# Pool setup and statistics ordering, a per-image gather scratch, and matmul-carried release counts in the hand-synchronised metaformer kernel

A Trainium2 kernel in raw Bass, reviewed for correctness before it was run.

## The reference

~~~python
import numpy as np
import jax
import jax.numpy as jnp
def _softmax(x, axis=-1):
    return jax.nn.softmax(x, axis=axis)
def _gelu(x):
    return jax.nn.gelu(x, approximate=True)
def _silu(x):
    return jax.nn.silu(x)
def _sigmoid(x):
    return jax.nn.sigmoid(x)
def _layernorm(x, axis=-1, eps=1e-5):
    m = jnp.mean(x, axis=axis, keepdims=True)
    v = jnp.var(x, axis=axis, keepdims=True)
    return (x - m) / jnp.sqrt(v + eps)
def _scatter_add(tgt, idx, src, axis=0):
    return tgt.at[idx].add(src)
def _segment_sum(src, seg, n):
    return jax.ops.segment_sum(src, seg, n)
kernel_name = 'mk_metaformer_d1_conv_nchw128_2e8c0a'
def setup_inputs(seed: int = 0):
    np.random.seed(seed)
    _w = jnp.asarray
    def _rec_inputs():
        import jax
        import jax.numpy as jnp
        _gk = jax.random.key(seed)
        x = -0.000125 + 0.9999 * jax.random.normal(jax.random.fold_in(_gk, 1), (16, 128, 128, 128), jnp.float32)
        return x
    x = _rec_inputs()
    def _L0_conv_setup():
        import jax, jax.numpy as jnp
        import numpy as np
        key = jax.random.key(seed)
        k1, k2 = jax.random.split(key)
        B, C, H, W = (16, 128, 128, 128)
        x = jax.random.normal(k1, (B, C, H, W), dtype=jnp.float32)
        w = jax.random.normal(k2, (C, C), dtype=jnp.float32) * (1.0 / np.sqrt(C))
        return {'x': x, 'w': w}
    _L0_conv_all = _L0_conv_setup()
    _L0_conv_in = {k: v for k, v in _L0_conv_all.items() if k in ('w', )}
    del _L0_conv_all
    def _L0_ffn_setup():
        import jax, jax.numpy as jnp
        import numpy as np
        B, S, D, E, H, O, K = (512, 2048, 128, 64, 512, 128, 8)
        key = jax.random.key(seed)
        k0, k1, k2, k3 = jax.random.split(key, 4)
        x = jax.random.normal(k0, (B, S, D), dtype=jnp.float32)
        gate_w = jax.random.normal(k1, (E, D), dtype=jnp.float32) * (1.0 / np.sqrt(D))
        gate_b = jnp.zeros((E,), dtype=jnp.float32)
        weight1 = jax.random.uniform(k2, (E, D + 1, H), dtype=jnp.float32, minval=-1.0, maxval=1.0) * (1.0 / np.sqrt(D + 1))
        weight2 = jax.random.uniform(k3, (E, H + 1, O), dtype=jnp.float32, minval=-1.0, maxval=1.0) * (1.0 / np.sqrt(H + 1))
        return {'x': x, 'gate_w': gate_w, 'gate_b': gate_b, 'weight1': weight1, 'weight2': weight2}
    _L0_ffn_all = _L0_ffn_setup()
    _L0_ffn_in = {k: v for k, v in _L0_ffn_all.items() if k in ('gate_w', 'gate_b', 'weight1', 'weight2', )}
    del _L0_ffn_all
    return {
        "x": x,
        "L0_conv_w": _L0_conv_in["w"],
        "L0_ffn_gate_w": _L0_ffn_in["gate_w"],
        "L0_ffn_gate_b": _L0_ffn_in["gate_b"],
        "L0_ffn_weight1": _L0_ffn_in["weight1"],
        "L0_ffn_weight2": _L0_ffn_in["weight2"],
    }
def reference(x, L0_conv_w, L0_ffn_gate_w, L0_ffn_gate_b, L0_ffn_weight1, L0_ffn_weight2):
    import jax
    import jax.numpy as jnp
    def _L0_conv_ref(x, w):
        import jax, jax.numpy as jnp
        import numpy as np
        B, C, H, W = x.shape
        N = H * W
        xf = x.reshape(B, C, N)
        gram = jnp.einsum('bcn,bdn->bcd', xf, xf) / N
        y = jnp.einsum('bcd,bdn->bcn', gram, xf)
        y = y.reshape(B, C, H, W)
        out = jnp.einsum('oc,bchw->bohw', w, y)
        return out
    def _L0_ffn_ref(x, gate_w, gate_b, weight1, weight2):
        import jax, jax.numpy as jnp
        import numpy as np
        B, S, D, E, H, O, K = (512, 2048, 128, 64, 512, 128, 8)
        Bn, Sn, Dn = x.shape
        logits = jnp.einsum('bsd,ed->bse', x, gate_w) + gate_b
        probs = jax.nn.softmax(logits, axis=1)
        vals, idx = jax.lax.top_k(probs.transpose(0, 2, 1), K)
        topv = vals.transpose(0, 2, 1)
        topi = idx.transpose(0, 2, 1)
        flat_idx = topi.reshape(Bn, K * E)
        gathered = jnp.take_along_axis(x, flat_idx[:, :, None], axis=1)
        gathered = gathered.reshape(Bn, K, E, Dn)
        pooled = jnp.einsum('bked,bke->bed', gathered, topv)
        ones = jnp.ones((E, Bn, 1), dtype=x.dtype)
        h = jnp.concatenate([pooled.transpose(1, 0, 2), ones], axis=-1)
        h = jax.nn.gelu(jnp.einsum('ebd,edh->ebh', h, weight1), approximate=False)
        h = jnp.concatenate([h, ones], axis=-1)
        out = jnp.einsum('ebh,eho->ebo', h, weight2)
        out = out.transpose(1, 0, 2)
        weighted = jnp.einsum('beo,bke->bkeo', out, topv).reshape(Bn, K * E, O)
        outputs = jnp.zeros((Bn, Sn, O), dtype=x.dtype)
        outputs = outputs.at[jnp.arange(Bn)[:, None], flat_idx].add(weighted)
        return outputs
    def _gn(v, G=32, eps=1e-5):
        B_, C_, H_, W_ = v.shape
        g = v.reshape(B_, G, C_ // G, H_, W_)
        m = jnp.mean(g, axis=(2, 3, 4), keepdims=True)
        s = jnp.var(g, axis=(2, 3, 4), keepdims=True)
        return ((g - m) / jnp.sqrt(s + eps)).reshape(v.shape)
    def _ln_c(v, eps=1e-6):
        m = jnp.mean(v, axis=1, keepdims=True)
        s = jnp.var(v, axis=1, keepdims=True)
        return (v - m) / jnp.sqrt(s + eps)
    def _ln_t(v, eps=1e-5):
        m = jnp.mean(v, axis=-1, keepdims=True)
        s = jnp.var(v, axis=-1, keepdims=True)
        return (v - m) / jnp.sqrt(s + eps)
    def _to_tokens(v):
        B_, C_, H_, W_ = v.shape
        return v.reshape(B_, C_, H_ * W_).transpose(0, 2, 1)
    def _from_tokens(t, like):
        B_, C_, H_, W_ = like.shape
        return t.transpose(0, 2, 1).reshape(B_, C_, H_, W_)
    x = x + _L0_conv_ref(_ln_c(x), L0_conv_w)
    t = _to_tokens(x)
    t = t + _L0_ffn_ref(_ln_t(t), L0_ffn_gate_w, L0_ffn_gate_b, L0_ffn_weight1, L0_ffn_weight2)
    x = _from_tokens(t, x)
    return x
_drawn_inputs = setup_inputs
def setup_inputs(seed=0):
    import zlib
    import numpy as np
    out = dict(_drawn_inputs(seed))
    spreads = {'L0_ffn_gate_b': (0.0, 0.1)}
    factors = {'L0_ffn_gate_w': 8.0, 'L0_ffn_weight1': 8.0, 'L0_ffn_weight2': 8.0}
    for name, (base, spread) in spreads.items():
        noise = np.random.default_rng([zlib.crc32(name.encode()), seed]).standard_normal(out[name].shape)
        drawn = base * np.exp(spread * noise) if base else spread * noise
        out[name] = jnp.asarray(drawn.astype(out[name].dtype))
    for name, factor in factors.items():
        out[name] = (out[name] * factor).astype(out[name].dtype)
    return out
~~~

## The kernel before

This version failed with a data race:

~~~text
RaceCondition: Serialization hazard (Pool instruction with Q7 core 4 writing SBUF partitions 64-79 then Pool instruction with Q7 core 0 writing SBUF partitions 64-79): the earlier instruction is Pool instruction #12 and engine Pool is only synchronized with Pool instructions through #9 when the current instruction issues; two Q7 cores both reading, or both writing, the same 16 SBUF partitions at the same time can corrupt data and hang the Pool engine (seen on trn2 hardware). Make the Pool engine wait for the earlier instruction's completion before it issues the current one.
Earlier instruction:
I-511 :  PL Memset out=[dt.float32@P_set+8192:[[8200, 128], [1, 8]]] mode=Const constant=0  update:S[s_const]++1
Current instruction:
I-513 :  PL Memset out=[dt.float32@row0_set+64:[[1, 64], [1, 1]]] mode=Const constant=1174405120  update:S[s_const]++1
~~~

~~~python
import concourse.bass as bass
from concourse import mybir
from contextlib import ExitStack
B, C, N = 16, 128, 128 * 128
E, H, O, K = 64, 512, 128, 8
HALF = N // 2
T = 128
IH = 4
GT = 2 * IH
NG = N // (GT * T)
NC = 2 * NG
XP = 8
XW = HALF // XP
TAIL = 8
HC = H // 128
EQ = 4
NJ = 4
JT = HALF // NJ
NQ = 8
def build(nc, x, conv_w, gate_w, gate_b, w1, w2, out):
    f32, bf16, u32 = mybir.dt.float32, mybir.dt.bfloat16, mybir.dt.uint32
    ALU, ACT, AX = mybir.AluOpType, mybir.ActivationFunctionType, mybir.AxisListType
    tok = nc.dram_tensor("tok_scratch", (B, 2, T, N // (2 * T), C), f32, kind="Internal").ap()
    prob = nc.dram_tensor("prob_scratch", (B, 128, HALF), f32, kind="Internal").ap()
    eout = nc.dram_tensor("eout_scratch", (B, E, O), f32, kind="Internal").ap()
    tok_rows = tok.rearrange("b h p t c -> (b h p t) c")
    ctx = ExitStack()
    with ctx:
        def sb(name, shape, dt=f32):
            return ctx.enter_context(nc.sbuf_tensor(name, shape, dt))
        def sem(name):
            return ctx.enter_context(nc.semaphore(name))
        bank = [ctx.enter_context(nc.psum_tensor(f"bank{i}", [128, 512], f32)) for i in range(8)]
        X = sb("X", [128, 2, HALF])
        P = sb("P", [128, HALF + TAIL])
        hit = sb("hit", [128, HALF + TAIL], bf16)
        ident = sb("ident", [128, 128])
        fold = sb("fold", [128, E])
        convT = sb("convT", [128, 128])
        gwT = sb("gwT", [128, E])
        gb = sb("gb", [128, 1])
        ones = sb("ones", [1, B])
        mhalf = sb("mhalf", [128, GT])
        row0 = sb("row0", [128, 1])
        zT = sb("zT", [128, 2, GT, 128])
        yT = sb("yT", [128, 2, 512])
        x2T = sb("x2T", [128, 4, 2, IH, 128])
        x2 = sb("x2", [128, 2, 512])
        Ls = sb("Ls", [128, 2, IH, 2, E])
        st = sb("st", [128, 2, GT, 6])
        r1 = sb("r1", [128, NG * GT])
        nmr1 = sb("nmr1", [128, NG * GT])
        r2 = sb("r2", [128, 2, GT])
        gram = sb("gram", [128, 128])
        BT = sb("BT", [128, 128])
        pt = sb("pt", [128, 8, GT])
        cand = sb("cand", [128, NG * 8])
        top = sb("top", [128, 8])
        candm = sb("candm", [64, 16])
        e16 = sb("e16", [64, 16])
        rep16 = sb("rep16", [64, 16])
        selm = sb("selm", [64, 16])
        u8 = sb("u8", [64, 8])
        sel = sb("sel", [128, 8])
        negmax = sb("negmax", [128, 1])
        esum = sb("esum", [128, 1])
        es = sb("es", [64, 2])
        sinv = sb("sinv", [128, B])
        inv = sb("inv", [128, 1])
        idx = sb("idx", [128, 8], u32)
        ia = sb("ia", [128, 8], u32)
        ib = sb("ib", [128, 8], u32)
        rows = sb("rows", [128, 8], u32)
        G = sb("G", [128, K, 128])
        stg = sb("stg", [128, K, 6])
        rw = sb("rw", [128, K])
        nmrw = sb("nmrw", [128, K])
        U = sb("U", [128, K, 128])
        pooled = sb("pooled", [128, B, E])
        W1s = sb("W1s", [128, EQ, H])
        W1bs = sb("W1bs", [1, EQ, H])
        W2s = sb("W2s", [128, EQ, HC, O])
        W2bs = sb("W2bs", [1, EQ, O])
        Xf = X[:, :, :].rearrange("p h n -> p (h n)")
        Pf = P[:, 0:HALF]
        W1 = [W1s[:, :, :], Xf[:, 4096:6144].rearrange("p (e h) -> p e h", e=EQ)]
        W2 = [W2s[:, :, :, :], Xf[:, 6144:8192].rearrange("p (e a o) -> p e a o", e=EQ, a=HC)]
        W1b = [W1bs[:, :, :], Xf[0:1, 8192:10240].rearrange("p (e h) -> p e h", e=EQ)]
        W2b = [W2bs[:, :, :], Xf[0:1, 10240:10752].rearrange("p (e o) -> p e o", e=EQ)]
        hT = [Xf[:, s * 256:(s + 1) * 256].rearrange("p (e h b) -> p e h b", e=EQ, h=HC) for s in range(2)]
        Osb = [Xf[0:B, 512 + s * 512:1024 + s * 512] for s in range(2)]
        O2 = Xf[:, 14336:16384].rearrange("p (b o) -> p b o", b=B)
        xin = [Pf[:, s * 4096:(s + 1) * 4096].rearrange("p (h t c) -> p h t c", h=2, c=C) for s in range(2)]
        pin = [Xf[:, s * 2048:(s + 1) * 2048] for s in range(2)]
        osb = [Xf[:, 4096 + s * 4096:8192 + s * 4096].rearrange("p (h n) -> p h n", h=2) for s in range(2)]
        Ob = [Xf[:, 12288 + s * 128:12416 + s * 128] for s in range(2)]
        s_const = sem("s_const")
        s_ident = sem("s_ident")
        s_small = sem("s_small")
        s_gwc = sem("s_gwc")
        s_tr0 = sem("s_tr0")
        s_prep = sem("s_prep")
        x_loaded = [sem(f"x_loaded{j}") for j in range(XP)]
        xT_ready = sem("xT_ready")
        st1_ready = sem("st1_ready")
        norm1_ready = sem("norm1_ready")
        z_ready = sem("z_ready")
        gram_done = sem("gram_done")
        gram_copied = sem("gram_copied")
        bt_done = sem("bt_done")
        bt_copied = sem("bt_copied")
        y_ready = sem("y_ready")
        yT_ready = sem("yT_ready")
        x2T_ready = sem("x2T_ready")
        x2_tr = sem("x2_tr")
        x2_ready = sem("x2_ready")
        logit_done = sem("logit_done")
        st2_ready = sem("st2_ready")
        norm2_ready = sem("norm2_ready")
        lscaled = sem("lscaled")
        lT_done = sem("lT_done")
        l_ready = sem("l_ready")
        x2T_stored = [sem(f"x2T_stored{s}") for s in range(4)]
        negmax_ready = sem("negmax_ready")
        exp_ready = sem("exp_ready")
        p_ready = sem("p_ready")
        p_stored = sem("p_stored")
        rows_ready = sem("rows_ready")
        gathered = sem("gathered")
        stg_ready = sem("stg_ready")
        normg_ready = sem("normg_ready")
        u_ready = sem("u_ready")
        pool_done = sem("pool_done")
        pooled_ready = sem("pooled_ready")
        dve_step = sem("dve_step")
        cand_done = sem("cand_done")
        u8_done = sem("u8_done")
        sel_done = sem("sel_done")
        pool_step = sem("pool_step")
        w_loaded = [sem(f"w_loaded{s}") for s in range(2)]
        w_used = [sem(f"w_used{s}") for s in range(2)]
        up_done = [sem(f"up_done{s}") for s in range(2)]
        gelu_done = [sem(f"gelu_done{s}") for s in range(2)]
        down_done = [sem(f"down_done{s}") for s in range(2)]
        o_ready = [sem(f"o_ready{s}") for s in range(2)]
        o_stored = [sem(f"o_stored{s}") for s in range(2)]
        o2_loaded = sem("o2_loaded")
        o2_ready = sem("o2_ready")
        ob_ready = sem("ob_ready")
        blk_loaded = [sem(f"blk_loaded{s}") for s in range(2)]
        blk_used = [sem(f"blk_used{s}") for s in range(2)]
        sc_done = sem("sc_done")
        ev = [sem(f"ev{q}") for q in range(NQ)]
        out_stored = [sem(f"out_stored{s}") for s in range(2)]
        DVE_STEPS = 14
        POOL_STEPS = NG * 15 + 11
        block = ctx.enter_context(nc.Block())
        def xtile(k, h, i):
            return X[:, h, (k * IH + i) * T:(k * IH + i + 1) * T]
        @block.sync
        def _(sp):
            sp.dma_start(gram[:, :], conv_w).then_inc(s_small, 16)
            sp.dma_start(BT[0:E, :], gate_w).then_inc(s_small, 16)
            for h in range(2):
                sp.dma_start(gb[h * E:(h + 1) * E, :], gate_b.rearrange("(e a) -> e a", a=1)).then_inc(s_small, 16)
            def load_x(b, j):
                src = x[b].rearrange("c (h n) -> c h n", h=2)
                sp.dma_start(X[:, :, j * XW:(j + 1) * XW], src[:, :, j * XW:(j + 1) * XW]).then_inc(x_loaded[j], 16)
            def load_w(q, s):
                e = q * EQ
                sp.dma_start(W1[s], w1[bass.ds(e, EQ), 0:C, :].rearrange("e c h -> c e h")).then_inc(w_loaded[s], 16)
                sp.dma_start(W1b[s], w1[bass.ds(e, EQ), C:C + 1, :].rearrange("e c h -> c e h")).then_inc(w_loaded[s], 16)
                for i in range(EQ):
                    sp.dma_start(W2[s][:, i], w2[e + i, 0:H, :].rearrange("(a p) o -> p a o", p=128)).then_inc(w_loaded[s], 16)
                sp.dma_start(W2b[s], w2[bass.ds(e, EQ), H:H + 1, :].rearrange("e c h -> c e h")).then_inc(w_loaded[s], 16)
            for j in range(XP):
                load_x(0, j)
            load_w(0, 0)
            def image(b, more):
                for k in range(NG):
                    sp.wait_ge(x2T_ready, b * NC + 2 * k + 2)
                    sp.dma_start(tok[b, :, :, k * IH:(k + 1) * IH, :].rearrange("h p t c -> p h t c"),
                                 x2T[:, k % 4]).then_inc(x2T_stored[k % 4], 16)
                    if more and k % 2 == 1:
                        sp.wait_ge(y_ready, b * NC + 2 * k + 2)
                        load_x(b + 1, k // 2)
                sp.wait_ge(p_ready, b + 1)
                sp.dma_start(prob[b], P[:, 0:HALF]).then_inc(p_stored, 16)
            with sp.Fori(0, B - 1) as b:
                image(b, True)
            image(B - 1, False)
            sp.wait_ge(y_ready, B * NC)
            load_w(1, 1)
            def store_o(kk, s):
                sp.wait_ge(o_ready[s], kk + 1)
                q = kk * 2 + s
                sp.dma_start(eout[:, bass.ds(q * EQ, EQ), :], Osb[s].rearrange("b (e o) -> b e o", o=O)).then_inc(o_stored[s], 16)
            with sp.Fori(0, E // EQ // 2 - 1) as kk:
                for s in range(2):
                    store_o(kk, s)
                    sp.wait_ge(w_used[s], kk + 1)
                    load_w(kk * 2 + 2 + s, s)
            for s in range(2):
                store_o(E // EQ // 2 - 1, s)
            for s in range(2):
                sp.wait_ge(o_stored[s], 16 * (E // EQ // 2))
            for h in range(2):
                sp.dma_start(O2[h * E:(h + 1) * E], eout.rearrange("b e o -> e b o")).then_inc(o2_loaded, 16)
            sp.wait_ge(p_stored, 16 * B)
            for s in range(4):
                sp.wait_ge(x2T_stored[s], 16 * B * NG // 4)
            with sp.Fori(0, B) as b:
                for j in range(NJ):
                    s = j % 2
                    sp.wait_ge(blk_used[s], b * (NJ // 2) + j // 2)
                    sp.dma_start(xin[s], tok[b, :, :, j * (JT // T):(j + 1) * (JT // T), :].rearrange("h p t c -> p h t c")
                                 ).then_inc(blk_loaded[s], 16)
                    sp.dma_start(pin[s], prob[b, :, j * JT:(j + 1) * JT]).then_inc(blk_loaded[s], 16)
        @block.gpsimd
        def _(pool):
            pool.memset(ident[:, :], 0.0).then_inc(s_ident, 1)
            pool.memset(fold[:, :], 0.0).then_inc(s_ident, 1)
            pool.wait_ge(s_ident, 2)
            pool.affine_select(out=ident[:, :], in_=ident[:, :], compare_op=ALU.not_equal, fill=1.0, base=0,
                               pattern=[[-1, 128]], channel_multiplier=1).then_inc(s_ident, 1)
            pool.affine_select(out=fold[:, :], in_=fold[:, :], compare_op=ALU.not_equal, fill=1.0, base=0,
                               pattern=[[-1, E]], channel_multiplier=1).then_inc(s_ident, 1)
            pool.wait_ge(s_ident, 4)
            pool.affine_select(out=fold[:, :], in_=fold[:, :], compare_op=ALU.not_equal, fill=1.0, base=-E,
                               pattern=[[-1, E]], channel_multiplier=1).then_inc(s_const, 1)
            pool.memset(mhalf[:, :], -0.5).then_inc(s_const, 1)
            pool.memset(P[:, HALF:HALF + TAIL], 0.0).then_inc(s_const, 1)
            pool.memset(row0[0:E, :], 0.0).then_inc(s_const, 1)
            pool.memset(row0[E:128, :], float(HALF)).then_inc(s_const, 1)
            pool.memset(ones[:, :], 1.0).then_inc(s_const, 1)
            pool.wait_ge(s_const, 6)
            def image(b):
                n = [0]
                imgs = pool.snap(b + 1)
                stored = pool.snap(b * (NG // 4 * 16) + NG // 4 * 16)
                def step(ins):
                    n[0] += 1
                def rsqrt(src, r, eps):
                    w = src.shape[1]
                    d, d2, c, v = (pt[:, i, 0:w] for i in range(4))
                    step(pool.tensor_tensor(d, src[:, :, 1], src[:, :, 4], ALU.subtract))
                    step(pool.tensor_tensor(c, src[:, :, 2], src[:, :, 5], ALU.add))
                    step(pool.tensor_tensor(d2, d, d, ALU.mult))
                    step(pool.tensor_scalar(v, d2, 0.25, eps, ALU.mult, ALU.add))
                    step(pool.tensor_scalar(d, c, 1.0 / C, None, ALU.mult))
                    step(pool.tensor_tensor(c, v, d, ALU.add))
                    return pool.tensor_tensor(r, c, mhalf[:, 0:w], ALU.pow)
                def negmean(src, w):
                    step(pool.tensor_tensor(pt[:, 4, 0:w], src[:, :, 1], src[:, :, 4], ALU.add))
                    step(pool.tensor_scalar(pt[:, 5, 0:w], pt[:, 4, 0:w], -0.5, None, ALU.mult))
                for k in range(NG):
                    pool.wait_ge(st1_ready, b * NG + k + 1)
                    if k == 0:
                        pool.wait_ge(yT_ready, b * NC)
                    r = r1[:, k * GT:(k + 1) * GT]
                    step(rsqrt(st[:, k % 2], r, 1e-6))
                    negmean(st[:, k % 2], GT)
                    pool.tensor_tensor(nmr1[:, k * GT:(k + 1) * GT], pt[:, 5, 0:GT], r, ALU.mult).then_inc(norm1_ready, 1)
                for k in range(NG):
                    pool.wait_ge(st2_ready, b * NG + k + 1)
                    pool.wait_ge(lscaled, b * NG + max(k - 1, 0))
                    rsqrt(st[:, k % 2], r2[:, k % 2], 1e-5).then_inc(norm2_ready, 1)
                for s in range(4):
                    pool.wait_ge(x2T_stored[s], stored)
                pool.wait_ge(rows_ready, imgs)
                pool.tensor_tensor(pt[:, 7, 0:1], mhalf[:, 0:1], mhalf[:, 0:1], ALU.add)
                for i in range(K):
                    pool.indirect_dma_start(out=G[:, i, :], out_offset=None, in_=tok_rows[:, :],
                                            in_offset=bass.IndirectOffsetOnAxis(ap=rows[:, i:i + 1], axis=0),
                                            ).then_inc(gathered, 16)
                pool.wait_ge(stg_ready, b + 1)
                step(rsqrt(stg[:, :, :], pt[:, 6, 0:K], 1e-5))
                negmean(stg[:, :, :], K)
                step(pool.tensor_tensor(pt[:, 7, 0:K], pt[:, 6, 0:K], sel[:, :], ALU.mult))
                step(pool.tensor_scalar(rw[:, :], pt[:, 7, 0:K], inv[:, 0:1], None, ALU.mult))
                pool.tensor_tensor(nmrw[:, :], rw[:, :], pt[:, 5, 0:K], ALU.mult).then_inc(normg_ready, 1)
                assert n[0] == POOL_STEPS
            with pool.Fori(0, B) as b:
                image(b)
        @block.scalar
        def _(act):
            def image(b):
                for k in range(NG):
                    act.wait_ge(norm1_ready, b * NG + k + 1)
                    act.wait_ge(xT_ready, b * NG + k + 1)
                    act.wait_ge(gram_done, b * NG + max(k - 1, 0))
                    for t in range(GT):
                        h, i = t // IH, t % IH
                        c = k * GT + t
                        ins = act.activation(zT[:, k % 2, t, :], bank[2 * (k % 2) + h][:, i * 128:(i + 1) * 128],
                                             ACT.Identity, bias=nmr1[:, c:c + 1], scale=r1[:, c:c + 1])
                    ins.then_inc(z_ready, 1)
                act.wait_ge(gram_done, (b + 1) * NG)
                act.activation(gram[:, :], bank[4][:, 0:128], ACT.Copy, scale=1.0 / N).then_inc(gram_copied, 1)
                act.wait_ge(bt_done, b + 1)
                act.activation(BT[:, :], bank[5][:, 0:128], ACT.Copy).then_inc(bt_copied, 1)
                def copy_x2(g):
                    act.wait_ge(x2_tr, b * NC + g + 1)
                    act.wait_ge(logit_done, b * NC + max(g - 1, 0))
                    act.activation(x2[:, g % 2, :], bank[4 + g % 2][:, :], ACT.Copy).then_inc(x2_ready, 1)
                def copy_l(k):
                    act.wait_ge(lT_done, b * NG + k + 1)
                    if k == 0:
                        act.wait_ge(p_stored, b * 16)
                    act.activation(P[:, k * 512:(k + 1) * 512], bank[7][:, :], ACT.Identity,
                                   bias=gb[:, 0:1]).then_inc(l_ready, 1)
                for g in range(NC + 1):
                    if g < NC:
                        k, cc = g // 2, g % 2
                        act.wait_ge(y_ready, b * NC + g + 1)
                        act.wait_ge(x2T_ready, b * NC + max(g - 1, 0))
                        for t in range(4):
                            c = k * GT + (t // 2) * IH + cc * 2 + t % 2
                            ins = act.activation(yT[:, g % 2, t * 128:(t + 1) * 128],
                                                 bank[g % 2][:, t * 128:(t + 1) * 128], ACT.Copy, scale=r1[:, c:c + 1])
                        ins.then_inc(yT_ready, 1)
                    if g >= 1:
                        copy_x2(g - 1)
                    if g >= 5 and g % 2 == 1:
                        copy_l((g - 5) // 2)
                for k in range(NG - 2, NG):
                    copy_l(k)
                act.wait_ge(negmax_ready, b + 1)
                act.activation(e16[:, :], candm[:, :], ACT.Exp, bias=negmax[0:64, 0:1])
                act.activation(P[:, 0:HALF], P[:, 0:HALF], ACT.Exp, bias=negmax[:, 0:1],
                               accum_out=esum[:, 0:1]).then_inc(exp_ready, 1)
                act.wait_ge(normg_ready, b + 1)
                act.wait_ge(pool_done, b)
                for i in range(K):
                    ins = act.activation(U[:, i, :], G[:, i, :], ACT.Identity, bias=nmrw[:, i:i + 1], scale=rw[:, i:i + 1])
                ins.then_inc(u_ready, 1)
            act.wait_ge(s_small, 64)
            act.wait_ge(s_const, 6)
            with act.Fori(0, B) as b:
                image(b)
            with act.Fori(0, E // EQ // 2) as kk:
                for s in range(2):
                    act.wait_ge(up_done[s], kk + 1)
                    act.wait_ge(down_done[s], kk)
                    act.activation(hT[s].rearrange("p e h b -> p (e h b)"), bank[s][:, 0:EQ * HC * B],
                                   ACT.Gelu).then_inc(gelu_done[s], 1)
            with act.Fori(0, B) as b:
                for j in range(NJ):
                    s = j % 2
                    act.wait_ge(out_stored[s], (b * (NJ // 2) + j // 2) * 16)
                    for q in range(0, NQ, 2):
                        act.wait_ge(sc_done, b * NJ * NQ + j * NQ + q + 1)
                        act.activation(osb[s][:, q // 4, (q % 4) * 512:(q % 4 + 1) * 512], bank[q][:, :],
                                       ACT.Copy).then_inc(ev[q], 1)
                    for q in range(NQ):
                        act.wait_ge(ev[q], b * NJ + j + 1)
                    act.dma_start(out[b].rearrange("c (h n) -> c h n", h=2)[:, :, j * JT:(j + 1) * JT],
                                  osb[s]).then_inc(out_stored[s], 16)
            for s in range(2):
                act.wait_ge(out_stored[s], B * (NJ // 2) * 16)
        @block.vector
        def _(dve):
            dve.wait_ge(s_small, 64)
            dve.bn_stats(st[0:E, 0, 0, :], BT[0:E, :]).then_inc(s_gwc, 1)
            dve.wait_ge(s_gwc, 1)
            dve.bn_aggr(top[0:E, 0:2], st[0:E, 0, 0, :]).then_inc(s_gwc, 1)
            dve.wait_ge(s_gwc, 2)
            dve.tensor_scalar(U[0:E, 0, :], BT[0:E, :], top[0:E, 0:1], None, ALU.subtract).then_inc(s_gwc, 1)
            dve.wait_ge(s_tr0, 1)
            dve.tensor_copy(convT[:, :], bank[0][:, 0:128]).then_inc(s_prep, 1)
            dve.tensor_copy(gwT[:, :], bank[0][:, 128:128 + E]).then_inc(s_prep, 1)
            def image(b):
                n = [0]
                turn = dve.snap(b + 1)
                def step(ins):
                    n[0] += 1
                    ins.then_inc(dve_step, 1)
                    dve.wait_ge(dve_step, b * DVE_STEPS + n[0])
                def settled(ins, semaphore):
                    ins.then_inc(semaphore, 1)
                    dve.wait_ge(s_const, 6)
                    dve.wait_ge(semaphore, turn)
                for k in range(NG):
                    dve.wait_ge(xT_ready, b * NG + k + 1)
                    dve.wait_ge(norm1_ready, b * NG + max(k - 1, 0))
                    if k == 0:
                        dve.wait_ge(norm2_ready, b * NG)
                    for t in range(GT):
                        ins = dve.bn_stats(st[:, k % 2, t, :], bank[2 * (k % 2) + t // IH][:, (t % IH) * 128:(t % IH + 1) * 128])
                    ins.then_inc(st1_ready, 1)
                def scale_l(k):
                    dve.wait_ge(logit_done, b * NC + 2 * k + 2)
                    dve.wait_ge(norm2_ready, b * NG + k + 1)
                    dve.wait_ge(lT_done, b * NG + max(k - 1, 0))
                    dve.tensor_tensor(Ls[:, k % 2].rearrange("p i h e -> p h i e"),
                                      bank[6][:, :].rearrange("p (h i e) -> p h i e", h=2, i=IH),
                                      r2[:, k % 2].rearrange("p (h i) -> p h i", h=2).unsqueeze(3).to_broadcast([128, 2, IH, E]),
                                      ALU.mult).then_inc(lscaled, 1)
                def best(k):
                    done = dve.snap(b * NG + (k + 1))
                    dve.wait_ge(s_const, 6)
                    dve.wait_ge(l_ready, done)
                    return dve.max(cand[:, k * 8:(k + 1) * 8], P[:, k * 512:(k + 1) * 512])
                dve.wait_ge(norm1_ready, (b + 1) * NG)
                for g in range(NC):
                    k, cc = g // 2, g % 2
                    sl = k % 4
                    dve.wait_ge(yT_ready, b * NC + g + 1)
                    dve.wait_ge(y_ready, b * NC + g + 1)
                    if cc == 0:
                        dve.wait_ge(x2T_stored[sl], (b * (NG // 4) + k // 4) * 16)
                        dve.wait_ge(x2_tr, b * NC + max(2 * k - 6, 0))
                        dve.wait_ge(norm2_ready, b * NG + max(k - 1, 0))
                    dst = x2T[:, sl, :, 2 * cc:2 * cc + 2, :].rearrange("p h i c -> p h (i c)")
                    dve.tensor_tensor(dst, bank[2 + g % 2][:, :].rearrange("p (h n) -> p h n", h=2),
                                      yT[:, g % 2, :].rearrange("p (h n) -> p h n", h=2), ALU.add).then_inc(x2T_ready, 1)
                    dve.wait_ge(x2T_ready, b * NC + g + 1)
                    for t in range(4):
                        h, i = t // 2, 2 * cc + t % 2
                        ins = dve.bn_stats(st[:, k % 2, h * IH + i, :], x2T[:, sl, h, i, :])
                    if cc == 1:
                        ins.then_inc(st2_ready, 1)
                    if cc == 1 and k >= 1:
                        scale_l(k - 1)
                    if cc == 0 and k >= 3:
                        best(k - 3)
                scale_l(NG - 1)
                for k in range(NG - 3, NG):
                    ins = best(k)
                settled(ins, cand_done)
                step(dve.max(top[:, :], cand[:, :]))
                dve.tensor_copy(candm[:, 8:16], top[64:128, :])
                step(dve.tensor_copy(candm[:, 0:8], top[0:64, :]))
                step(dve.tensor_scalar(negmax[0:64, :], candm[:, 0:1], candm[:, 8:9], -1.0, ALU.max, ALU.mult))
                dve.tensor_copy(negmax[64:128, :], negmax[0:64, :]).then_inc(negmax_ready, 1)
                dve.wait_ge(s_const, 6)
                dve.wait_ge(exp_ready, turn)
                settled(dve.max(u8[:, :], e16[:, :]), u8_done)
                step(dve.match_replace(rep16[:, :], u8[:, :], e16[:, :], 0.0))
                step(dve.tensor_tensor(selm[:, :], e16[:, :], rep16[:, :], ALU.subtract))
                dve.tensor_copy(sel[64:128, :], selm[:, 8:16])
                step(dve.tensor_copy(sel[0:64, :], selm[:, 0:8]))
                step(dve.tensor_copy(es[:, 0:1], esum[64:128, :]))
                step(dve.tensor_tensor(es[:, 1:2], es[:, 0:1], esum[0:64, :], ALU.add))
                step(dve.reciprocal(inv[0:64, :], es[:, 1:2]))
                step(dve.tensor_copy(inv[64:128, :], inv[0:64, :]))
                settled(dve.tensor_copy(sinv[:, bass.ds(b, 1)], inv[:, :]), sel_done)
                step(dve.match_replace(hit[:, :], sel[:, :], P[:, :], -1.0))
                dve.scalar_tensor_tensor(P[:, :], hit[:, :], 0.0, P[:, :], ALU.is_lt, ALU.mult).then_inc(p_ready, 1)
                dve.wait_ge(s_const, 6)
                dve.wait_ge(p_ready, turn)
                step(dve.max_index(idx[:, :], sel[:, :], P[:, :]))
                dve.tensor_scalar(ia[:, :], idx[:, :], T - 1, 6, ALU.bitwise_and, ALU.logical_shift_left)
                step(dve.tensor_scalar(ib[:, :], idx[:, :], 7, None, ALU.logical_shift_right))
                step(dve.scalar_tensor_tensor(rows[:, :], ia[:, :], row0[:, 0:1], ib[:, :], ALU.add, ALU.add))
                dve.tensor_scalar(row0[:, :], row0[:, :], float(N), None, ALU.add).then_inc(rows_ready, 1)
                dve.wait_ge(gathered, b * (16 * K) + 16 * K)
                for i in range(K):
                    ins = dve.bn_stats(stg[:, i, :], G[:, i, :])
                ins.then_inc(stg_ready, 1)
                dve.wait_ge(pool_done, b + 1)
                dve.tensor_copy(pooled[:, bass.ds(b, 1), :].rearrange("p a e -> p (a e)"), bank[6][:, 0:E]).then_inc(pooled_ready, 1)
                assert n[0] == DVE_STEPS
            dve.wait_ge(s_const, 6)
            with dve.Fori(0, B) as b:
                image(b)
            with dve.Fori(0, E // EQ // 2) as kk:
                for s in range(2):
                    dve.wait_ge(down_done[s], kk + 1)
                    dve.wait_ge(o_stored[s], kk * 16)
                    dve.tensor_copy(Osb[s], bank[2 + s][0:B, :]).then_inc(o_ready[s], 1)
            dve.wait_ge(o2_loaded, 32)
            dve.tensor_tensor(O2, O2, sinv[:, :].unsqueeze(2).to_broadcast([128, B, O]), ALU.mult).then_inc(o2_ready, 1)
            dve.wait_ge(o2_ready, 1)
            with dve.Fori(0, B) as b:
                dve.wait_ge(sc_done, b * NJ * NQ)
                dve.tensor_copy(Ob[0], O2[:, bass.ds(b, 1), :].rearrange("p a o -> p (a o)")).then_inc(ob_ready, 1)
                for j in range(NJ):
                    s = j % 2
                    dve.wait_ge(out_stored[s], (b * (NJ // 2) + j // 2) * 16)
                    for q in range(1, NQ, 2):
                        dve.wait_ge(sc_done, b * NJ * NQ + j * NQ + q + 1)
                        dve.tensor_copy(osb[s][:, q // 4, (q % 4) * 512:(q % 4 + 1) * 512], bank[q][:, :]).then_inc(ev[q], 1)
        @block.tensor
        def _(pe):
            pe.wait_ge(s_const, 6)
            pe.wait_ge(s_gwc, 3)
            pe.wait_ge(s_small, 64)
            pe.transpose(bank[0][:, 0:128], gram[:, :], ident[:, :])
            pe.transpose(bank[0][:, 128:128 + E], U[0:E, 0, :], ident[0:E, 0:E]).then_inc(s_tr0, 1)
            pe.wait_ge(s_prep, 2)
            def image(b):
                def xT_tiles(k):
                    if k % 2 == 0:
                        pe.wait_ge(x_loaded[k // 2], b * 16 + 16)
                    pe.wait_ge(z_ready, b * NG + max(k - 1, 0))
                    for t in range(GT):
                        ins = pe.transpose(bank[2 * (k % 2) + t // IH][:, (t % IH) * 128:(t % IH + 1) * 128],
                                           xtile(k, t // IH, t % IH), ident[:, :])
                    ins.then_inc(xT_ready, 1)
                def gram_tiles(k):
                    pe.wait_ge(z_ready, b * NG + k + 1)
                    for t in range(GT):
                        z = zT[:, k % 2, t, :]
                        ins = pe.matmul(bank[4][:, 0:128], z, z, start=(k == 0 and t == 0), stop=(k == NG - 1 and t == GT - 1))
                    ins.then_inc(gram_done, 1)
                pe.wait_ge(x2T_ready, b * NC)
                pe.wait_ge(x2_ready, b * NC)
                xT_tiles(0)
                for k in range(NG):
                    if k + 1 < NG:
                        xT_tiles(k + 1)
                    gram_tiles(k)
                pe.wait_ge(gram_copied, b + 1)
                pe.matmul(bank[5][:, 0:128], gram[:, :], convT[:, :], start=True, stop=True).then_inc(bt_done, 1)
                pe.wait_ge(bt_copied, b + 1)
                def conv(g):
                    k, cc = g // 2, g % 2
                    pe.wait_ge(yT_ready, b * NC + max(g - 1, 0))
                    for t in range(4):
                        xt = xtile(k, t // 2, 2 * cc + t % 2)
                        pe.matmul(bank[g % 2][:, t * 128:(t + 1) * 128], xt, BT[:, :], start=True, stop=True)
                    pe.wait_ge(x2T_ready, b * NC + max(g - 1, 0))
                    for t in range(4):
                        xt = xtile(k, t // 2, 2 * cc + t % 2)
                        ins = pe.transpose(bank[2 + g % 2][:, t * 128:(t + 1) * 128], xt, ident[:, :])
                    ins.then_inc(y_ready, 1)
                def x2_back(g):
                    k, cc = g // 2, g % 2
                    pe.wait_ge(x2T_ready, b * NC + g + 1)
                    pe.wait_ge(x2_ready, b * NC + max(g - 1, 0))
                    for t in range(4):
                        ins = pe.transpose(bank[4 + g % 2][:, t * 128:(t + 1) * 128],
                                           x2T[:, k % 4, t // 2, 2 * cc + t % 2, :], ident[:, :])
                    ins.then_inc(x2_tr, 1)
                def logits(g):
                    k, cc = g // 2, g % 2
                    pe.wait_ge(x2_ready, b * NC + g + 1)
                    if cc == 0:
                        pe.wait_ge(lscaled, b * NG + k)
                        if k == 0:
                            pe.wait_ge(pooled_ready, b)
                    for t in range(4):
                        c = (t // 2) * IH + 2 * cc + t % 2
                        ins = pe.matmul(bank[6][:, c * E:(c + 1) * E], x2[:, g % 2, t * 128:(t + 1) * 128], gwT[:, :],
                                        start=True, stop=True)
                    ins.then_inc(logit_done, 1)
                def logits_T(k):
                    pe.wait_ge(lscaled, b * NG + k + 1)
                    pe.wait_ge(l_ready, b * NG + k)
                    for i in range(IH):
                        ins = pe.transpose(bank[7][:, i * 128:(i + 1) * 128], Ls[:, k % 2, i].rearrange("p h e -> p (h e)"), ident[:, :])
                    ins.then_inc(lT_done, 1)
                for g in range(NC + 2):
                    if g < NC:
                        conv(g)
                    if 1 <= g <= NC:
                        x2_back(g - 1)
                    if g >= 4 and g % 2 == 0:
                        logits_T((g - 4) // 2)
                    if g >= 2:
                        logits(g - 2)
                logits_T(NG - 1)
                pe.wait_ge(u_ready, b + 1)
                for i in range(K):
                    ins = pe.matmul(bank[6][:, 0:E], U[:, i, :], fold[:, :], start=(i == 0), stop=(i == K - 1))
                ins.then_inc(pool_done, 1)
            with pe.Fori(0, B) as b:
                image(b)
            pe.wait_ge(pooled_ready, B)
            with pe.Fori(0, E // EQ // 2) as kk:
                for s in range(2):
                    q = kk * 2 + s
                    pe.wait_ge(w_loaded[s], kk * (16 * 7) + 16 * 7)
                    pe.wait_ge(gelu_done[s], kk)
                    for i in range(EQ):
                        pv = pooled[:, :, bass.ds(q * EQ + i, 1)].rearrange("p b e -> p (b e)")
                        for hc in range(HC):
                            dst = bank[s][:, (i * HC + hc) * B:(i * HC + hc + 1) * B]
                            pe.matmul(dst, W1[s][:, i, hc * 128:(hc + 1) * 128], pv, start=True, stop=False)
                            ins = pe.matmul(dst, W1b[s][0:1, i, hc * 128:(hc + 1) * 128], ones[0:1, :], start=False, stop=True)
                    ins.then_inc(up_done[s], 1)
                    pe.wait_ge(gelu_done[s], kk + 1)
                    pe.wait_ge(o_ready[s], kk)
                    for i in range(EQ):
                        dst = bank[2 + s][0:B, i * O:(i + 1) * O]
                        for hc in range(HC):
                            pe.matmul(dst, hT[s][:, i, hc, :], W2[s][:, i, hc, :], start=(hc == 0), stop=False)
                        ins = pe.matmul(dst, ones[0:1, :], W2b[s][0:1, i, :], start=False, stop=True)
                    ins.then_inc(down_done[s], 1)
                    pe.nop().then_inc(w_used[s], 1)
            for s in range(2):
                pe.wait_ge(o_ready[s], E // EQ // 2)
            with pe.Fori(0, B) as b:
                pe.wait_ge(ob_ready, b + 1)
                for j in range(NJ):
                    s = j % 2
                    pe.wait_ge(blk_loaded[s], (b * (NJ // 2) + j // 2 + 1) * 32)
                    for q in range(NQ):
                        h, c0 = q // 4, (q % 4) * 512
                        pe.wait_ge(ev[q], b * NJ + j)
                        pe.matmul(bank[q][:, :], Ob[0][h * E:(h + 1) * E, :], pin[s][h * E:(h + 1) * E, c0:c0 + 512],
                                  start=True, stop=False)
                        for t in range(4):
                            ins = pe.matmul(bank[q][:, t * 128:(t + 1) * 128], xin[s][:, h, (q % 4) * 4 + t, :], ident[:, :],
                                            is_transpose=True, start=False, stop=(t == 3))
                        ins.then_inc(sc_done, 1)
                    pe.nop().then_inc(blk_used[s], 1)
_INS = ['x', 'L0_conv_w', 'L0_ffn_gate_w', 'L0_ffn_gate_b', 'L0_ffn_weight1', 'L0_ffn_weight2']
def kernel(**inputs):
    import numpy as _np
    import concourse.bacc as _bacc
    from concourse import mybir as _mybir
    from concourse.bass_utils import run_bass_kernel_spmd as _run
    nc = _bacc.Bacc("TRN2", target_bir_lowering=False, num_devices=1)
    arrays, args = {}, []
    for name in _INS:
        a = _np.ascontiguousarray(inputs[name])
        if name == 'x':
            a = a.reshape(B, C, N)
        arrays[f"in_{name}_dram"] = a
        args.append(nc.dram_tensor(f"in_{name}_dram", a.shape, _mybir.dt.from_np(a.dtype), kind="ExternalInput").ap())
    o = nc.dram_tensor("out_0_dram", (B, C, N), _mybir.dt.float32, kind="ExternalOutput").ap()
    build(nc, *args, o)
    r = _run(nc, [arrays], core_ids=[0])
    return r.results[0]["out_0_dram"].reshape(B, C, 128, 128)
~~~

## The change

The revision removes the Pool memset that started at partition 64 and makes each dependent Pool step wait for the step it reads. Gathers now read a one-image scratch, `cur`, written beside `tok`, so row numbers no longer depend on the image. The selection weight `wsel` is computed once on the Vector engine. Buffer releases that rode on PE `nop`s now ride on the last matmul that reads the buffer.

~~~diff
--- before.py
+++ after.py
@@ -22,9 +22,10 @@
     ALU, ACT, AX = mybir.AluOpType, mybir.ActivationFunctionType, mybir.AxisListType
     tok = nc.dram_tensor("tok_scratch", (B, 2, T, N // (2 * T), C), f32, kind="Internal").ap()
     prob = nc.dram_tensor("prob_scratch", (B, 128, HALF), f32, kind="Internal").ap()
     eout = nc.dram_tensor("eout_scratch", (B, E, O), f32, kind="Internal").ap()
-    tok_rows = tok.rearrange("b h p t c -> (b h p t) c")
+    cur = nc.dram_tensor("cur_scratch", (2, T, N // (2 * T), C), f32, kind="Internal").ap()
+    cur_rows = cur.rearrange("h p t c -> (h p t) c")
     ctx = ExitStack()
     with ctx:
         def sb(name, shape, dt=f32):
             return ctx.enter_context(nc.sbuf_tensor(name, shape, dt))
@@ -40,8 +41,10 @@
         gwT = sb("gwT", [128, E])
         gb = sb("gb", [128, 1])
         ones = sb("ones", [1, B])
         mhalf = sb("mhalf", [128, GT])
+        quarter = sb("quarter", [128, GT])
+        wsel = sb("wsel", [128, K])
         row0 = sb("row0", [128, 1])
         zT = sb("zT", [128, 2, GT, 128])
         yT = sb("yT", [128, 2, 512])
         x2T = sb("x2T", [128, 4, 2, IH, 128])
@@ -137,9 +140,8 @@
         u8_done = sem("u8_done")
         sel_done = sem("sel_done")
         pool_step = sem("pool_step")
         w_loaded = [sem(f"w_loaded{s}") for s in range(2)]
-        w_used = [sem(f"w_used{s}") for s in range(2)]
         up_done = [sem(f"up_done{s}") for s in range(2)]
         gelu_done = [sem(f"gelu_done{s}") for s in range(2)]
         down_done = [sem(f"down_done{s}") for s in range(2)]
         o_ready = [sem(f"o_ready{s}") for s in range(2)]
@@ -151,10 +153,10 @@
         blk_used = [sem(f"blk_used{s}") for s in range(2)]
         sc_done = sem("sc_done")
         ev = [sem(f"ev{q}") for q in range(NQ)]
         out_stored = [sem(f"out_stored{s}") for s in range(2)]
-        DVE_STEPS = 14
-        POOL_STEPS = NG * 15 + 11
+        DVE_STEPS = 13
+        POOL_STEPS = NG * 9 + 6
         block = ctx.enter_context(nc.Block())
         def xtile(k, h, i):
             return X[:, h, (k * IH + i) * T:(k * IH + i + 1) * T]
         @block.sync
@@ -180,8 +182,12 @@
                 for k in range(NG):
                     sp.wait_ge(x2T_ready, b * NC + 2 * k + 2)
                     sp.dma_start(tok[b, :, :, k * IH:(k + 1) * IH, :].rearrange("h p t c -> p h t c"),
                                  x2T[:, k % 4]).then_inc(x2T_stored[k % 4], 16)
+                    if k == 0:
+                        sp.wait_ge(gathered, b * (16 * K))
+                    sp.dma_start(cur[:, :, k * IH:(k + 1) * IH, :].rearrange("h p t c -> p h t c"),
+                                 x2T[:, k % 4]).then_inc(x2T_stored[k % 4], 16)
                     if more and k % 2 == 1:
                         sp.wait_ge(y_ready, b * NC + 2 * k + 2)
                         load_x(b + 1, k // 2)
                 sp.wait_ge(p_ready, b + 1)
@@ -197,9 +203,9 @@
                 sp.dma_start(eout[:, bass.ds(q * EQ, EQ), :], Osb[s].rearrange("b (e o) -> b e o", o=O)).then_inc(o_stored[s], 16)
             with sp.Fori(0, E // EQ // 2 - 1) as kk:
                 for s in range(2):
                     store_o(kk, s)
-                    sp.wait_ge(w_used[s], kk + 1)
+                    sp.wait_ge(down_done[s], kk + 1)
                     load_w(kk * 2 + 2 + s, s)
             for s in range(2):
                 store_o(E // EQ // 2 - 1, s)
             for s in range(2):
@@ -207,9 +213,9 @@
             for h in range(2):
                 sp.dma_start(O2[h * E:(h + 1) * E], eout.rearrange("b e o -> e b o")).then_inc(o2_loaded, 16)
             sp.wait_ge(p_stored, 16 * B)
             for s in range(4):
-                sp.wait_ge(x2T_stored[s], 16 * B * NG // 4)
+                sp.wait_ge(x2T_stored[s], 32 * B * NG // 4)
             with sp.Fori(0, B) as b:
                 for j in range(NJ):
                     s = j % 2
                     sp.wait_ge(blk_used[s], b * (NJ // 2) + j // 2)
@@ -227,40 +233,42 @@
                                pattern=[[-1, E]], channel_multiplier=1).then_inc(s_ident, 1)
             pool.wait_ge(s_ident, 4)
             pool.affine_select(out=fold[:, :], in_=fold[:, :], compare_op=ALU.not_equal, fill=1.0, base=-E,
                                pattern=[[-1, E]], channel_multiplier=1).then_inc(s_const, 1)
-            pool.memset(mhalf[:, :], -0.5).then_inc(s_const, 1)
+            pool.memset(mhalf[:, :], -0.5)
+            pool.memset(quarter[:, :], 0.25).then_inc(s_const, 1)
             pool.memset(P[:, HALF:HALF + TAIL], 0.0).then_inc(s_const, 1)
+            pool.memset(row0[:, :], float(HALF)).then_inc(s_const, 1)
+            pool.memset(ones[:, :], 1.0).then_inc(s_const, 1)
+            pool.wait_ge(s_const, 5)
             pool.memset(row0[0:E, :], 0.0).then_inc(s_const, 1)
-            pool.memset(row0[E:128, :], float(HALF)).then_inc(s_const, 1)
-            pool.memset(ones[:, :], 1.0).then_inc(s_const, 1)
             pool.wait_ge(s_const, 6)
             def image(b):
                 n = [0]
                 imgs = pool.snap(b + 1)
-                stored = pool.snap(b * (NG // 4 * 16) + NG // 4 * 16)
-                def step(ins):
+                stored = pool.snap(b * (NG // 4 * 32) + NG // 4 * 32)
+                def settle(ins):
                     n[0] += 1
+                    ins.then_inc(pool_step, 1)
+                    pool.wait_ge(pool_step, b * POOL_STEPS + n[0])
                 def rsqrt(src, r, eps):
                     w = src.shape[1]
-                    d, d2, c, v = (pt[:, i, 0:w] for i in range(4))
-                    step(pool.tensor_tensor(d, src[:, :, 1], src[:, :, 4], ALU.subtract))
-                    step(pool.tensor_tensor(c, src[:, :, 2], src[:, :, 5], ALU.add))
-                    step(pool.tensor_tensor(d2, d, d, ALU.mult))
-                    step(pool.tensor_scalar(v, d2, 0.25, eps, ALU.mult, ALU.add))
-                    step(pool.tensor_scalar(d, c, 1.0 / C, None, ALU.mult))
-                    step(pool.tensor_tensor(c, v, d, ALU.add))
-                    return pool.tensor_tensor(r, c, mhalf[:, 0:w], ALU.pow)
-                def negmean(src, w):
-                    step(pool.tensor_tensor(pt[:, 4, 0:w], src[:, :, 1], src[:, :, 4], ALU.add))
-                    step(pool.tensor_scalar(pt[:, 5, 0:w], pt[:, 4, 0:w], -0.5, None, ALU.mult))
+                    diff, sq, both, part, total, nmean, v = (pt[:, i, 0:w] for i in range(7))
+                    pool.tensor_tensor(diff, src[:, :, 1], src[:, :, 4], ALU.subtract)
+                    pool.tensor_tensor(total, src[:, :, 1], src[:, :, 4], ALU.add)
+                    settle(pool.tensor_tensor(both, src[:, :, 2], src[:, :, 5], ALU.add))
+                    pool.tensor_tensor(sq, diff, diff, ALU.mult)
+                    pool.tensor_scalar(nmean, total, -0.5, None, ALU.mult)
+                    settle(pool.tensor_scalar(part, both, 1.0 / C, eps, ALU.mult, ALU.add))
+                    settle(pool.tensor_tensor(sq, sq, quarter[:, 0:w], ALU.mult))
+                    settle(pool.tensor_tensor(v, sq, part, ALU.add))
+                    return pool.tensor_tensor(r, v, mhalf[:, 0:w], ALU.pow)
                 for k in range(NG):
                     pool.wait_ge(st1_ready, b * NG + k + 1)
                     if k == 0:
                         pool.wait_ge(yT_ready, b * NC)
                     r = r1[:, k * GT:(k + 1) * GT]
-                    step(rsqrt(st[:, k % 2], r, 1e-6))
-                    negmean(st[:, k % 2], GT)
+                    settle(rsqrt(st[:, k % 2], r, 1e-6))
                     pool.tensor_tensor(nmr1[:, k * GT:(k + 1) * GT], pt[:, 5, 0:GT], r, ALU.mult).then_inc(norm1_ready, 1)
                 for k in range(NG):
                     pool.wait_ge(st2_ready, b * NG + k + 1)
                     pool.wait_ge(lscaled, b * NG + max(k - 1, 0))
@@ -269,16 +277,14 @@
                     pool.wait_ge(x2T_stored[s], stored)
                 pool.wait_ge(rows_ready, imgs)
                 pool.tensor_tensor(pt[:, 7, 0:1], mhalf[:, 0:1], mhalf[:, 0:1], ALU.add)
                 for i in range(K):
-                    pool.indirect_dma_start(out=G[:, i, :], out_offset=None, in_=tok_rows[:, :],
+                    pool.indirect_dma_start(out=G[:, i, :], out_offset=None, in_=cur_rows[:, :],
                                             in_offset=bass.IndirectOffsetOnAxis(ap=rows[:, i:i + 1], axis=0),
                                             ).then_inc(gathered, 16)
                 pool.wait_ge(stg_ready, b + 1)
-                step(rsqrt(stg[:, :, :], pt[:, 6, 0:K], 1e-5))
-                negmean(stg[:, :, :], K)
-                step(pool.tensor_tensor(pt[:, 7, 0:K], pt[:, 6, 0:K], sel[:, :], ALU.mult))
-                step(pool.tensor_scalar(rw[:, :], pt[:, 7, 0:K], inv[:, 0:1], None, ALU.mult))
+                settle(rsqrt(stg[:, :, :], pt[:, 7, 0:K], 1e-5))
+                settle(pool.tensor_tensor(rw[:, :], pt[:, 7, 0:K], wsel[:, :], ALU.mult))
                 pool.tensor_tensor(nmrw[:, :], rw[:, :], pt[:, 5, 0:K], ALU.mult).then_inc(normg_ready, 1)
                 assert n[0] == POOL_STEPS
             with pool.Fori(0, B) as b:
                 image(b)
@@ -348,9 +354,9 @@
                 for j in range(NJ):
                     s = j % 2
                     act.wait_ge(out_stored[s], (b * (NJ // 2) + j // 2) * 16)
                     for q in range(0, NQ, 2):
-                        act.wait_ge(sc_done, b * NJ * NQ + j * NQ + q + 1)
+                        act.wait_ge(sc_done, (b * NJ + j) * (NQ - 1) + q + 1)
                         act.activation(osb[s][:, q // 4, (q % 4) * 512:(q % 4 + 1) * 512], bank[q][:, :],
                                        ACT.Copy).then_inc(ev[q], 1)
                     for q in range(NQ):
                         act.wait_ge(ev[q], b * NJ + j + 1)
@@ -407,9 +413,9 @@
                     sl = k % 4
                     dve.wait_ge(yT_ready, b * NC + g + 1)
                     dve.wait_ge(y_ready, b * NC + g + 1)
                     if cc == 0:
-                        dve.wait_ge(x2T_stored[sl], (b * (NG // 4) + k // 4) * 16)
+                        dve.wait_ge(x2T_stored[sl], (b * (NG // 4) + k // 4) * 32)
                         dve.wait_ge(x2_tr, b * NC + max(2 * k - 6, 0))
                         dve.wait_ge(norm2_ready, b * NG + max(k - 1, 0))
                     dst = x2T[:, sl, :, 2 * cc:2 * cc + 2, :].rearrange("p h i c -> p h (i c)")
                     dve.tensor_tensor(dst, bank[2 + g % 2][:, :].rearrange("p (h n) -> p h n", h=2),
@@ -443,18 +449,18 @@
                 step(dve.tensor_copy(es[:, 0:1], esum[64:128, :]))
                 step(dve.tensor_tensor(es[:, 1:2], es[:, 0:1], esum[0:64, :], ALU.add))
                 step(dve.reciprocal(inv[0:64, :], es[:, 1:2]))
                 step(dve.tensor_copy(inv[64:128, :], inv[0:64, :]))
+                dve.tensor_scalar(wsel[:, :], sel[:, :], inv[:, 0:1], None, ALU.mult)
                 settled(dve.tensor_copy(sinv[:, bass.ds(b, 1)], inv[:, :]), sel_done)
                 step(dve.match_replace(hit[:, :], sel[:, :], P[:, :], -1.0))
                 dve.scalar_tensor_tensor(P[:, :], hit[:, :], 0.0, P[:, :], ALU.is_lt, ALU.mult).then_inc(p_ready, 1)
                 dve.wait_ge(s_const, 6)
                 dve.wait_ge(p_ready, turn)
                 step(dve.max_index(idx[:, :], sel[:, :], P[:, :]))
                 dve.tensor_scalar(ia[:, :], idx[:, :], T - 1, 6, ALU.bitwise_and, ALU.logical_shift_left)
                 step(dve.tensor_scalar(ib[:, :], idx[:, :], 7, None, ALU.logical_shift_right))
-                step(dve.scalar_tensor_tensor(rows[:, :], ia[:, :], row0[:, 0:1], ib[:, :], ALU.add, ALU.add))
-                dve.tensor_scalar(row0[:, :], row0[:, :], float(N), None, ALU.add).then_inc(rows_ready, 1)
+                dve.scalar_tensor_tensor(rows[:, :], ia[:, :], row0[:, 0:1], ib[:, :], ALU.add, ALU.add).then_inc(rows_ready, 1)
                 dve.wait_ge(gathered, b * (16 * K) + 16 * K)
                 for i in range(K):
                     ins = dve.bn_stats(stg[:, i, :], G[:, i, :])
                 ins.then_inc(stg_ready, 1)
@@ -472,15 +478,18 @@
             dve.wait_ge(o2_loaded, 32)
             dve.tensor_tensor(O2, O2, sinv[:, :].unsqueeze(2).to_broadcast([128, B, O]), ALU.mult).then_inc(o2_ready, 1)
             dve.wait_ge(o2_ready, 1)
             with dve.Fori(0, B) as b:
-                dve.wait_ge(sc_done, b * NJ * NQ)
+                dve.wait_ge(blk_used[(NJ - 1) % 2], b * (NJ // 2))
                 dve.tensor_copy(Ob[0], O2[:, bass.ds(b, 1), :].rearrange("p a o -> p (a o)")).then_inc(ob_ready, 1)
                 for j in range(NJ):
                     s = j % 2
                     dve.wait_ge(out_stored[s], (b * (NJ // 2) + j // 2) * 16)
                     for q in range(1, NQ, 2):
-                        dve.wait_ge(sc_done, b * NJ * NQ + j * NQ + q + 1)
+                        if q == NQ - 1:
+                            dve.wait_ge(blk_used[s], b * (NJ // 2) + j // 2 + 1)
+                        else:
+                            dve.wait_ge(sc_done, (b * NJ + j) * (NQ - 1) + q + 1)
                         dve.tensor_copy(osb[s][:, q // 4, (q % 4) * 512:(q % 4 + 1) * 512], bank[q][:, :]).then_inc(ev[q], 1)
         @block.tensor
         def _(pe):
             pe.wait_ge(s_const, 6)
@@ -587,9 +596,8 @@
                         for hc in range(HC):
                             pe.matmul(dst, hT[s][:, i, hc, :], W2[s][:, i, hc, :], start=(hc == 0), stop=False)
                         ins = pe.matmul(dst, ones[0:1, :], W2b[s][0:1, i, :], start=False, stop=True)
                     ins.then_inc(down_done[s], 1)
-                    pe.nop().then_inc(w_used[s], 1)
             for s in range(2):
                 pe.wait_ge(o_ready[s], E // EQ // 2)
             with pe.Fori(0, B) as b:
                 pe.wait_ge(ob_ready, b + 1)
@@ -603,10 +611,9 @@
                                   start=True, stop=False)
                         for t in range(4):
                             ins = pe.matmul(bank[q][:, t * 128:(t + 1) * 128], xin[s][:, h, (q % 4) * 4 + t, :], ident[:, :],
                                             is_transpose=True, start=False, stop=(t == 3))
-                        ins.then_inc(sc_done, 1)
-                    pe.nop().then_inc(blk_used[s], 1)
+                        ins.then_inc(blk_used[s] if q == NQ - 1 else sc_done, 1)
 _INS = ['x', 'L0_conv_w', 'L0_ffn_gate_w', 'L0_ffn_gate_b', 'L0_ffn_weight1', 'L0_ffn_weight2']
 def kernel(**inputs):
     import numpy as _np
     import concourse.bacc as _bacc
~~~

## The check

The check is the build for the chip, then a run in the instruction-level simulator with its race detector on. The run must end, and the outputs must be finite and agree with the reference within bounds. The ways it can end:

A. it passes
B. a data race: two accesses to the same memory (SBUF, PSUM or DRAM) that nothing orders, a PSUM bank conflict among them
C. a semaphore race: a wait that different increments can meet, or an increment or clear that is not ordered with a wait and can change what the wait sees
D. deadlock or hang: instructions wait on each other for ever, whether the build finds the cycle, the simulator stops, or the run times out
E. NaN or inf turns up in an output or on the way
F. wrong values: finite, but they differ from the reference by more than the check allows
G. a read of memory that was never written or still holds another tile's data, or an access out of bounds
H. the build refuses the kernel: no space, an operand or instruction that the hardware rules do not allow, or a check of the builder such as low-precision accumulation
I. the chip stops the program with an error

## The review, before the run

**Pool start-up.** The old hazard came from `row0[E:128]`, where core 0 served partitions 64-79. Every Pool compute operand now starts at partition 0, so core k keeps its own partitions. `s_const` gets fold 1, quarter 2, P tail 3, row0 4, ones 5. `wait_ge(s_const, 5)` precedes the overlapping `row0[0:E]` memset, which gives 6. `mhalf` has no increment, but the later `quarter` increment covers it in order.

**Pool arithmetic.** The Trainium skill's "GPSIMD Engine Reference" says consecutive Pool instructions are no barrier between cores. Here each read of a Pool result follows a `settle`.
- `rsqrt` settles 4 times. Loop one uses 5 per k, loop two 4, and the tail 6, so 16·9+6 = 150 = `POOL_STEPS`.
- `nmean` is `pt` row 5, as `nmr1` and `nmrw` expect. `v` is row 6 and the final root is row 7, so none collide.
- An unsettled last `pow` or `nmr1` is covered by the next trip's first settle, before rows 5 or 6 are rewritten.
- Variance is (M2a+M2b)/128 + eps + 0.25·diff², as before.

**`cur`.** Its rows are h·8192 + p·64 + tile, and `rows` is ((idx & 127) << 6) + (idx >> 7) + `row0`, at most 16383.
- Sixteen stores of four tiles fill all 64 tiles before the gather.
- Each slot gets 4 × 32 = 128 per image, matching `stored`. Vector's `(b*4 + k//4)*32` and SP's final 2048 also equal everything issued by then, so two stores sharing a semaphore cannot satisfy a wait early.
- Overwriting is held by `sp.wait_ge(gathered, b * (16 * K))` at k = 0. Those gathers waited for the earlier stores, so write-after-write is ordered too.
- No cycle appears: the gathers SP awaits need only stores already issued.

**Vector engine.** The image has 13 `step`s, matching `DVE_STEPS`. `wsel` follows the stepped `sel` and `inv`. Pool reads it after `stg_ready`. The next write follows `pool_done`, which depends on `normg_ready`. `rows` needs no step because `gathered` follows it.

**Weights.** `down_done[s]` rides on the last matmul of slot s, after all reads of W1 and W2. Seven loads give 112 per trip, the value PE waits for.

**Output loop.** `sc_done` now rises 7 per (b, j). The waits `(b*NJ+j)*7+q+1` cover q = 0..6, and q = 7 uses `blk_used[s] >= 2b + j//2 + 1`. `Ob[0]` is rewritten after `blk_used[1] >= 2b`, which is the previous image's j = 3. SP's reload count matches.

**PSUM.** Banks 0-3 alternate under `z_ready`, `yT_ready` and `x2T_ready`. Banks 4/5 are held by `x2_ready`, bank 6 by `lscaled` and `pooled_ready`, bank 7 by `l_ready`. The final loop uses `ev[q]`. Vector and Scalar reads of one xT bank are ordered through `norm1_ready`. The final fp32 transposes add onto a bank whose 512 columns the preceding `start=True` matmul wrote. The skill's "PSUM — Partial Sum Buffer" limits never-accumulating transposes to 1- and 2-byte elements.

**Aliases and capacity.** The X aliases follow `y_ready >= B*NC`. The P aliases follow `p_stored` and a chain through `pooled_ready`. SBUF totals roughly 190 KiB per partition. The P tail is zeroed, so no unwritten bytes are read.

**Numerics.** Dropping the mean in `conv` is valid because the normalised channels sum to zero. `e16` and P use the same Exp and bias, so value matching is exact. A near-tie for eighth place could flip a token, but its weight is small.

**Least trusted place.** The dummy `pool.tensor_tensor(pt[:, 7, 0:1], ...)` sits directly before the indirect DMAs with no wait between. If the detector charges the `rows` index reads to other Q7 cores, a serialization hazard would return there. `rows` itself is ordered by `rows_ready`, and the dummy touches none of its bytes. The earlier run also stopped in set-up, so later code has no demonstrated clean run.

Chances: A 64%, B 14%, C 4%, D 4%, E 2%, F 6%, G 2%, H 3%, I 1%.

Forecast: A

## The result

The version passed the check.

## Why

The only earlier run shown stopped in Pool set-up, so no Pool code behind that point had been exercised. The passing run covers the whole program, but no run with a part left out is shown, so which lines were strictly needed is argued from the code.

**Row-offset set-up.** The old message paired core 4 and core 0 on partitions 64-79. A memset over all 128 partitions serves 64-79 with core 4, while `pool.memset(row0[E:128, :], float(HALF))` served them with core 0. The new `pool.memset(row0[:, :], float(HALF))` starts at partition 0, so core 4 serves 64-79 again. Five increments precede `pool.wait_ge(s_const, 5)`: fold, quarter, P tail, row0 and ones. The memset of `row0[0:E, :]` makes six, the number that Pool, Scalar, Vector and Tensor await. Waiting for six before it would hang. Swapping the two row0 memsets would leave 8192 in the first 64 partitions and gather wrong but valid tokens.

**Pool chain.** `settle` attaches an increment and waits for it. Four per `rsqrt` give 5 per k in loop one, 4 in loop two and 6 in the tail: 16·9+6 = 150, the value of `POOL_STEPS`. Unmarked instructions before a settled one are covered, because each core works through its own partitions in order. Whether the settles were needed is not settled: all these operands start at partition 0, so no partition changes core.

**The one-image scratch.** Row numbers run to 16383, the last row of `cur`. Each k stores slot k % 4 twice, so a slot gains 4·32 = 128 per image, and `stored` asks for that. Left at 64 per image, that wait would not cover each slot's last pair of stores, and the gathers could start before those had landed, a DRAM race; Vector's own `x2T_stored` waits, ahead of `rows_ready`, cover only the earlier ones. Keeping the old `float(N)` advance of `row0` would take image 1 past the end of `cur`.

The next image's overwrite waits on `sp.wait_ge(gathered, b * (16 * K))`. A second path exists: SP also needs `x2T_ready` for that image, which Vector raises only after its own `gathered` wait. The run does not show whether the direct wait was required.

**Weight release.** The old release was `pe.nop().then_inc(w_used[s], 1)`. The Trainium skill's "PSUM — Partial Sum Buffer" says a nop's increment can fire while the matmul is still in flight. The new wait, `sp.wait_ge(down_done[s], kk + 1)`, follows an increment on the last matmul that reads slot s. The old form's outcome is not run, since the earlier version stopped first. SP's `store_o(kk, s)` also waits for `o_ready[s]`, which Vector raises after `down_done[s]`, so that path ordered the reload in the old form too.

**Output loop.** `ins.then_inc(blk_used[s] if q == NQ - 1 else sc_done, 1)` leaves seven `sc_done` increments per (b, j), 16·4·7 = 448 in all. The waits use `(b * NJ + j) * (NQ - 1) + q + 1`, so the last asks for 63·7+7 = 448. With the old stride of eight, the last Scalar wait would ask for 63·8+7 = 511 and never be met. Vector reads bank 7 on `blk_used`, and rewrites `Ob[0]` after `blk_used[1] >= 2b`, the end of the previous image.

**`wsel`.** It is computed after stepped `sel` and `inv`, and Pool reads it after `stg_ready`. Vector reaches its next write only after `pool_done`, which depends on Pool's `normg_ready`.

## On a chip

No chip run is shown. The race message says the Q7 overlap was seen on trn2 hardware, and by the code that overlap is gone; whether the simulator's detector covers every order the chip needs, and whether ScalarE's exponential or Pool's `ALU.pow` keeps the outputs within bounds there, rests on nothing shown.

## The review in hindsight

The forecast was right. It was decided by checking counts against their waits: 150 Pool steps, 128 per slot of `x2T_stored`, 112 for the weights and seven `sc_done` per block, with the row0 overlap closed by the operand's start partition.

One argument is looser than it looks. The review supports the settles with the rule about Pool instructions whose data crosses cores, yet its own first paragraph shows that every Pool compute operand now starts at partition 0, so each core rereads only its own partitions. That rule therefore does not show the settles were needed.

The review also credits the `gathered` wait on SP alone for protecting `cur`, although the chain from Vector's `gathered` wait to `x2T_ready` gives the same order. The place it trusted least, the dummy operation before the gathers, raised no error.

## What to carry to other kernels

On Pool, check the start partition of every operand: a slice that starts at partition 64 hands those partitions to different Q7 cores from those of a full-height instruction, and if both instructions read, or both write, those partitions, the two need a wait or an explicit drain between them. When increments move from one semaphore to another, recount the total per trip and compare it with the last wait of the last trip. On the Tensor engine, whose matmuls complete in program order, carry a buffer's release on the last matmul that reads it, because a trailing nop's increment does not mean that matmul has finished. When a scratch shrinks to one image, recheck the row numbers, the completion count before the read and the wait before the overwrite.
